# State-space layer followed by grouped attention over top-scoring routed tokens

A Trainium2 kernel in raw Bass, and a series of changes to it. Each change is traced through the code, then its result is given.

The kernel first runs a gated state-space layer in blocks of 512 tokens, then picks the top tokens per batch and group on VectorE, and then attends over the gathered rows for each of 4 groups and 8 batches. In `heads_of`, `scores(h)` multiplies queries and keys on TensorE, takes the exponential on ScalarE into `pf`, and splits it into a high and a low fp16 half in `ph`. `values(h)` multiplies those halves with the values, divides by the sum and writes the head's 64 columns of `ohl`, which `finish` transposes and projects. `done` and `landed` return a mark, a semaphore and a count, and `after` waits for marks. Most reused buffers are `Slot` objects whose `free` list holds the marks of their last readers.

## The inputs

The reference program's inputs, by name, type and shape:

~~~text
L0_attn_x: float32 [8, 1024, 512]
L0_attn_ln_w: float32 [512]
L0_attn_ln_b: float32 [512]
L0_attn_in_proj_w: float32 [2320, 512]
L0_attn_conv_w: float32 [1280, 4]
L0_attn_conv_b: float32 [1280]
L0_attn_A_log: float32 [16]
L0_attn_D: float32 [16]
L0_attn_dt_bias: float32 [16]
L0_attn_gamma: float32 [1024]
L0_attn_out_proj_w: float32 [512, 1024]
L0_ffn_w_qr: float32 [4, 512]
L0_ffn_w_kvr: float32 [4, 512]
L0_ffn_w_q: float32 [4, 512, 512]
L0_ffn_w_kv: float32 [4, 1024, 512]
L0_ffn_w_out: float32 [4, 512, 512]
L0_ffn_null_kv: float32 [2, 4, 8, 1, 64]
L0_ffn_null_token: float32 [1, 1, 512]
~~~

## The kernel

This version passes the check below. Parts that the changes do not touch are left out, as marked.

~~~python
from contextlib import ExitStack
import concourse.bass as bass
from concourse import mybir
from concourse.alu_op_type import AluOpType as ALU
ACT = mybir.ActivationFunctionType
AX = mybir.AxisListType
F32 = mybir.dt.float32
F16 = mybir.dt.float16
I32 = mybir.dt.int32
P = 128
NB, L, D = 8, 1024, 512
T = NB * L
KD = D // P
DI, NS, NH, HD = 1024, 128, 16, 64
CH = DI + 2 * NS
NCT = CH // P
KI = DI // P
TAPS = 4
BLK = 512
CK = BLK // P
NBLK = T // BLK
WC = DI + CH
G, NQ, NK, H, DH = 4, 512, 256, 8, 64
QT, KT = NQ // P, NK // P
NR = NB * 2 * G
NT = T // P
TPS = L // P
ROW = D + 2 * G
EPS = 1e-5
WS = 64.0
MS = 16.0
RES0 = P
C_ID, C_U, C_J, C_K, C_BASE, C_BATCH = 0, P, 2 * P, 2 * P + QT, 2 * P + QT + 1, 2 * P + QT + 2
C_N = C_BATCH + NB
class Engine:
    def __init__(self, eng, sem):
        self.eng, self.sem, self.n, self.seen = eng, sem, 0, {}
    def after(self, *marks):
        for m in marks:
            if m is None:
                continue
            if type(m) is list:
                self.after(*m)
                continue
            name, sem, value = m
            if self.seen.get(name, 0) < value:
                self.eng.wait_ge(sem, value)
                self.seen[name] = value
    def done(self, ins):
        self.n += 1
        ins.then_inc(self.sem, 1)
        return (id(self), self.sem, self.n)
class Slot:
    count = 0
    def __init__(self, t, sem=None):
        self.t, self.free, self.sem, self.n = t, [], sem, 0
    @property
    def free(self):
        return self._free
    @free.setter
    def free(self, marks):
        self._free = marks
        Slot.count += 1
        self.since = Slot.count
    def landed(self, dma):
        self.n += 16
        dma.then_inc(self.sem, 16)
        return (id(self), self.sem, self.n)
class Feed:
    def __init__(self, gen, total):
        self.gen, self.total, self.spent, self.live = gen, total, 0.0, True
    def to(self, share):
        while self.live and (share >= 1 or self.spent < share * self.total):
            try:
                self.spent += next(self.gen)
            except StopIteration:
                self.live = False
class Part:
    def __init__(self, feed, share):
        self.feed, self.share = feed, share
    def to(self, share):
        self.feed.to(min(share, 1) * self.share)
def weave(main, *feeds):
    while main.live:
        main.to(main.spent / main.total + 1e-6)
        for f in feeds:
            f.to(min(main.spent / main.total, 0.999))
    for f in feeds:
        f.to(1)
def program(nc, x, w_in, ln_w, ln_b, conv_w, conv_b, a_log, d_skip, dt_bias, gamma, w_out,
            w_route, wq, wkv, wo, null_k, null_v, null_tok, consts, out):
    ctx = ExitStack()
    with ctx:
        def sem(name):
            return ctx.enter_context(nc.semaphore(name))
        PE = Engine(nc.tensor, sem("pe_done"))
        V = Engine(nc.vector, sem("dve_done"))
        A = Engine(nc.scalar, sem("act_done"))
        Q = Engine(nc.gpsimd, sem("pool_done"))
        SP = Engine(nc.sync, sem("sp_done"))
        pe, ve, ac, po, sp = nc.tensor, nc.vector, nc.scalar, nc.gpsimd, nc.sync
        def scratch(name, shape, dt):
            return nc.dram_tensor(name, shape, dt, kind="Internal").ap()
        rows_d = scratch("rows", (T, ROW), F32)
        skip_d = scratch("skip", (T, D), F32)
        acc_d = scratch("acc", (T, D), F32)
        cum_d = scratch("cum", (NBLK, NH, BLK), F32)
        rank_d = scratch("rank", (NR, L), F16)
        res_d = [scratch(f"results{b}", (RES0 + G * NQ, D), F32) for b in range(NB)]
        pairs = [Slot(ctx.enter_context(nc.psum_tensor(f"pair{i}", [P, 1024], F32))) for i in range(2)]
        singles = [Slot(ctx.enter_context(nc.psum_tensor(f"bank{i}", [P, 512], F32))) for i in range(4)]
        pools = {"pair": pairs, "single": singles}
        def bank(kind):
            s = min((s for s in pools[kind] if s.free is not None), key=lambda s: s.since)
            PE.after(s.free)
            s.free = None
            return s
        def sb(stack, name, shape, dt):
            return stack.enter_context(nc.sbuf_tensor(name, shape, dt))
        cst = sb(ctx, "cst", [P, C_N], F32)
        id16 = sb(ctx, "id16", [P, P], F16)
        neghalf = sb(ctx, "neghalf", [P, CK], F32)
        logit = sb(ctx, "logit", [P, TPS, NB, 2 * G], F32)
        load_const, load_small, load_wout, load_null = (Slot(None, sem(f"s_load{i}")) for i in range(4))
# ... lines 125 to 134 left out
        with mam:
# ... lines 136 to 150 left out
            with prep:
# ... lines 152 to 160 left out
                CW = (WC + NH) // NC5
# ... lines 162 to 321 left out
            def front(i):
# ... lines 323 to 366 left out
                NW = 2 * G + NH
# ... lines 368 to 424 left out
                def silu(ct, c_):
                    A.after(c_.ready, xs.free if ct == 0 else None)
                    m_th = A.done(ac.activation(xs.t[:, ct, :], c_.t[:], ACT.Tanh))
                    V.after(m_th)
                    m_xs = V.done(ve.scalar_tensor_tensor(xs.t[:, ct, :], xs.t[:, ct, :], 1.0, c_.t[:], ALU.add, ALU.mult))
                    c_.free = [m_xs]
                    return m_xs
# ... lines 432 to 490 left out
                if i + 1 < NBLK:
                    yield from statistics(i + 1)
            norm_of, yT_of, yn_m = {}, {}, [None]
            bc.chunk = de.chunk = None
            def load_decay(ch):
                i, c = divmod(ch, CK)
                SP.after(bc.free, cum_marks[i])
                bc.chunk = ch
                bc.got = bc.landed(sp.dma_start(bc.t[:], cum_d[i][:, c * P:(c + 1) * P].partition_broadcast(P)))
            def load_skip(ch):
                sk = skipb[ch % 2]
                SP.after(sk.free, skip_marks[ch // CK])
                sk.got = sk.landed(sp.dma_start(sk.t[:], skip_d[ch * P:(ch + 1) * P, :]))
            def differences(ch):
                i, c = divmod(ch, CK)
                Q.after(bc.got, front_out[i][2] if i in front_out else None, de.free)
                de.chunk = ch
                de.got = Q.done(po.tensor_tensor(de.t[:], cum_t[i % 2].t[:, c, :].unsqueeze(2).to_broadcast([P, NH, P]),
                                                 bc.t[:], ALU.subtract))
            def square(ch):
                yf, m_y = norm_of[ch]
                A.after(m_y, yhl.free)
                yn_m[0] = A.done(ac.activation(yhl.t[:, 0, :], yf, ACT.Square, accum_out=yn[:, 0:1]))
            def root(ch):
                V.after(yn_m[0])
                m = V.done(ve.tensor_scalar(yn[:, 1:2], yn[:, 0:1], 1.0 / DI, EPS, ALU.mult, ALU.add))
                Q.after(m)
                yn_m[0] = Q.done(po.tensor_tensor(yn[:, 2:3], yn[:, 1:2], neghalf[:, 0:1], ALU.pow))
            def split_high(ch):
                A.after(yn_m[0])
                yn_m[0] = A.done(ac.activation(yhl.t[:, 0, :], norm_of[ch][0], ACT.Copy, scale=yn[:, 2:3]))
            def split_low(ch):
                V.after(yn_m[0])
                m_l = V.done(ve.scalar_tensor_tensor(yhl.t[:, 1, :], norm_of[ch][0], yn[:, 2:3], yhl.t[:, 0, :],
                                                     ALU.mult, ALU.subtract))
                yb.free = [yn_m[0], m_l]
                norm_of[ch] = m_l
            def turn_y(ch):
                PE.after(norm_of[ch])
                pt = bank("pair")
                pt16 = pt.t[:].bitcast(F16)
                for j in range(2 * KI):
                    ins = pe.transpose(pt16[:, j * P:(j + 1) * P], yhl.t[:, j // KI, (j % KI) * P:(j % KI + 1) * P], id16[:])
                m_t = PE.done(ins)
                yhl.free = [m_t]
                A.after(m_t, yT.free)
                m_yT = A.done(ac.copy(yT.t[:].bitcast(F32).rearrange("p j t -> p (j t)"), pt.t[:]))
                pt.free = [m_yT]
                yT_of[ch] = m_yT
# ... lines 540 to 559 left out
            def back(i):
# ... lines 561 to 565 left out
                for c in range(CK):
# ... lines 567 to 673 left out
                    if ch > 0:
                        yield from project(ch - 1)
                    if ch + 1 < NBLK * CK:
                        load_skip(ch + 1)
# ... lines 678 to 718 left out
        with top:
# ... lines 720 to 725 left out
            rk16 = sb(top, "rk16", [NR, L], F16)
            key = sb(top, "key", [NR, 4], I32)
            num = sb(top, "num", [NR, 4], F32)
            idx_f = sb(top, "idx_f", [P, TPS, NR], F32)
# ... lines 730 to 738 left out
            V.done(ve.memset(zero[:], 0.0))
            m = V.done(ve.memset(key[:], 0))
            found, cand, inv, ok = (key[:, j:j + 1] for j in range(4))
            val = num[:, 0:1]
            ks = cst[0:NR, C_K:C_K + 1]
            MIN = -2 ** 31
            def decode(src):
                m = V.done(ve.tensor_scalar(inv, src, 31, -1, ALU.arith_shift_right, ALU.bitwise_xor))
                V.after(m)
                m = V.done(ve.tensor_scalar(inv, inv, MIN, None, ALU.bitwise_or))
                V.after(m)
                m = V.done(ve.tensor_tensor(val.bitcast(I32), inv, src, ALU.bitwise_xor))
                V.after(m)
            for bit in range(31, -1, -1):
                V.after(m)
                m = V.done(ve.tensor_scalar(cand, found, MIN if bit == 31 else 1 << bit, None, ALU.bitwise_or))
                V.after(m)
                decode(cand)
                m = V.done(ve.tensor_scalar(junk[:], lg[:], val, 0.0, ALU.is_ge, ALU.add, accum_out=num[:, 1:2]))
                V.after(m)
                m = V.done(ve.tensor_tensor(ok, num[:, 1:2], ks, ALU.is_ge))
                V.after(m)
                m = V.done(ve.copy_predicated(found, ok, cand))
            V.after(m)
            decode(found)
            m = V.done(ve.tensor_scalar(gt[:], lg[:], val, 0.0, ALU.is_gt, ALU.add, accum_out=num[:, 1:2]))
            m2 = V.done(ve.tensor_scalar(eq[:], lg[:], val, None, ALU.is_equal))
            V.after(m2)
            m = V.done(ve.tensor_tensor(num[:, 2:3], ks, num[:, 1:2], ALU.subtract))
            m = V.done(ve.tensor_tensor_scan(rk[:], eq[:], zero[:], 0.0, ALU.add, ALU.add))
            V.after(m)
            m = V.done(ve.scalar_tensor_tensor(eq[:], rk[:], num[:, 2:3], eq[:], ALU.is_le, ALU.mult))
            V.after(m)
            m = V.done(ve.tensor_tensor(gt[:], gt[:], eq[:], ALU.add))
            V.after(m)
            m = V.done(ve.tensor_tensor_scan(rk[:], gt[:], zero[:], 0.0, ALU.add, ALU.add))
            V.after(m)
            m_rk = V.done(ve.tensor_copy(rk16[:], rk[:]))
            SP.after(m_rk)
            m_rank = s_rank.landed(sp.dma_start(rank_d, rk16[:]))
            m = V.done(ve.scalar_tensor_tensor(eq[:], rk[:], cst[0:NR, C_BASE:C_BASE + 1], gt[:], ALU.add, ALU.mult))
            V.after(m)
            PE.after(m)
            for c in range(TPS):
                bk = bank("single")
                pe.transpose(bk.t[:, 0:NR], eq[:, c * P:(c + 1) * P], cst[0:NR, C_ID:C_ID + NR])
                m = PE.done(pe.transpose(bk.t[:, NR:2 * NR], gt[:, c * P:(c + 1) * P], cst[0:NR, C_ID:C_ID + NR]))
                V.after(m)
                m_ix = V.done(ve.tensor_copy(idx_f[:, c, :], bk.t[:, 0:NR]))
                m = V.done(ve.tensor_copy(selt[:, c, :], bk.t[:, NR:2 * NR]))
                bk.free = [m]
            V.after(m)
            m = V.done(ve.tensor_reduce(cnt[:], selt[:].rearrange("p c (b j) -> p c b j", b=NB)[:, :, :, 0:G], AX.X, ALU.add))
            V.after(m)
            m = V.done(ve.tensor_scalar(none[:], cnt[:], 0.0, None, ALU.is_equal))
            V.after(m)
            idx0 = idx_f[:].rearrange("p c (b j) -> p c b j", b=NB)[:, :, :, 0]
            m = V.done(ve.tensor_tensor(idx0, idx0, none[:], ALU.add))
            V.after(m)
            V.done(ve.tensor_copy(idx_tok[:], idx_f[:]))
            m = V.done(ve.tensor_scalar(cnt[:], cnt[:], 1.0, None, ALU.max))
            V.after(m)
            m_cnt = V.done(ve.reciprocal(cnt[:], cnt[:]))
            top_end = [m_cnt, m_rank]
        for e in (PE, V, A, Q, SP):
            e.after(top_end)
        NW = 4 * D
        wts = [[Slot(sb(ctx, f"w{h}{i}", [P, KD, NW], F16)) for h in ("hi", "lo")] for i in range(2)]
        SC = 256
        wst = [Slot(sb(ctx, f"wst{i}", [P, KD, SC], F32), sem(f"s_wst{i}")) for i in range(2)]
        rbc = [Slot(sb(ctx, f"rbc{i}", [P, L], F16), sem(f"s_rbc{i}")) for i in range(2)]
        rjunk = sb(ctx, "rjunk", [P, L], F16)
        slot_f = sb(ctx, "slot_f", [P, QT + KT], F32)
        slot_i = [Slot(sb(ctx, f"slot_i{i}", [P, QT + KT], I32)) for i in range(2)]
        gat = [Slot(sb(ctx, f"gat{i}", [P, ROW], F32), sem(f"s_gat{i}")) for i in range(QT + KT)]
        kscore = Slot(sb(ctx, "kscore", [P, KT], F32))
        qscore = [Slot(sb(ctx, f"qscore{i}", [P, QT], F32)) for i in range(2)]
        xq = Slot(sb(ctx, "xq", [P, 2 * KD, NQ], F16))
        xk = Slot(sb(ctx, "xk", [P, 2 * KD, NK], F16))
        qa = [Slot(sb(ctx, f"qa{i}", [P, H, NQ], F16)) for i in range(2)]
        qb = [Slot(sb(ctx, f"qb{i}", [P, H, NQ], F16)) for i in range(1)]
        KW = NK + 2
        ka = [Slot(sb(ctx, f"ka{i}", [P, H, KW], F16)) for i in range(2)]
        kb = [Slot(sb(ctx, f"kb{i}", [P, H, NK], F16)) for i in range(2)]
        vhi = [Slot(sb(ctx, f"vhi{i}", [P, KT, H, DH + 1], F16)) for i in range(2)]
        vlo = [Slot(sb(ctx, f"vlo{i}", [P, KT, H, DH], F16)) for i in range(2)]
        nkf = [Slot(sb(ctx, f"nkf{i}", [DH, H], F32), sem(f"s_nkf{i}")) for i in range(2)]
        nkl = [Slot(sb(ctx, f"nkl{i}", [DH, 2, H], F16)) for i in range(2)]
        nvf = [Slot(sb(ctx, f"nvf{i}", [H, DH + 1], F32), sem(f"s_nvf{i}")) for i in range(2)]
        nvd = sb(ctx, "nvd", [H, H, DH + 1], F32)
        nvb = [Slot(sb(ctx, f"nvb{i}", [96, H, DH + 1], F16)) for i in range(2)]
        smx = sb(ctx, "smx", [P, QT, H], F32)
        snl = sb(ctx, "snl", [P, QT, H], F32)
        pnl = sb(ctx, "pnl", [P, QT, H], F32)
        pnm = sb(ctx, "pnm", [P, QT, 104], F16)
        pnT = sb(ctx, "pnT", [104, NQ], F16)
        pf = [Slot(sb(ctx, f"pf{i}", [P, KT, NQ], F32)) for i in range(2)]
        ph = [Slot(sb(ctx, f"ph{i}", [P, 2, KT, NQ], F16)) for i in range(2)]
        rden = sb(ctx, "rden", [P, H, QT], F32)
        of = [Slot(sb(ctx, f"of{i}", [P, QT, DH], F32)) for i in range(2)]
        ohl = Slot(sb(ctx, "ohl", [P, 2, QT, D], F16))
        oT = [Slot(sb(ctx, f"oT{i}", [P, 2 * KD, P], F16)) for i in range(2)]
        res = [Slot(sb(ctx, f"res{i}", [P, D], F32), sem(f"s_res{i}")) for i in range(2)]
        accb = [Slot(sb(ctx, f"accb{i}", [P, D], F32), sem(f"s_accb{i}")) for i in range(2)]
        stored = [Slot(None, sem(f"s_out{i}")) for i in range(2)]
        spare = [h.t[:].rearrange("p k n -> p (k n)").bitcast(F32) for h in wts[G % 2]]
        gres = [[Slot(spare[0][:, (i * G + g) * D:(i * G + g + 1) * D], sem(f"s_gres{i}{g}")) for g in range(G)]
                for i in range(2)]
        held = [spare[1][:, c * D:(c + 1) * D] for c in range(TPS)]
        SCALE = DH ** -0.5
        m = V.done(ve.memset(pnm[:], 0.0))
        for i in range(2):
            m = V.done(ve.memset(nvb[i].t[:], 0.0))
            m = V.done(ve.memset(vhi[i].t[:], 1.0))
            m = V.done(ve.tensor_scalar(kb[i].t[DH:DH + H, :, :],
                                        cst[0:H, C_ID:C_ID + H].unsqueeze(2).to_broadcast([H, H, NK]), MS, None, ALU.mult))
            m = V.done(ve.memset(nvf[i].t[:], 1.0))
        m_z = V.done(ve.memset(res[0].t[:], 0.0))
        zero_rows = Slot(None, sem("s_zero_rows"))
        SP.after(m_z)
        SP.after(load_null.landed(sp.dma_start(res[0].t[1:2, :], null_tok)))
        for b in range(NB):
            m_zero = zero_rows.landed(sp.dma_start(res_d[b][0:RES0, :], res[0].t[:]))
        res[0].free = [m_zero]
        for e in (PE, V, A, Q):
            e.after(m_z)
        res_marks = [m_zero]
        def split_weights(g):
            wh, wl = wts[g % 2]
            for n in range(NW // SC):
                s = wst[n % 2]
                c0_ = n * SC
                src = (wq[g][:, c0_:c0_ + SC] if c0_ < D else wkv[g][:, c0_ - D:c0_ - D + SC] if c0_ < 3 * D
                       else wo[g][:, c0_ - 3 * D:c0_ - 3 * D + SC])
                SP.after(s.free)
                got = s.landed(sp.dma_start(s.t[:], src.rearrange("(k p) n -> p k n", p=P)))
                cs = slice(n * SC, (n + 1) * SC)
                A.after(got, wh.free if n == 0 else None)
                m = A.done(ac.mul(wh.t[:, :, cs], s.t[:], WS))
                V.after(m, wl.free if n == 0 else None)
                for k in range(KD):
                    m = V.done(ve.scalar_tensor_tensor(wl.t[:, k, cs], s.t[:, k, :], WS, wh.t[:, k, cs], ALU.mult, ALU.subtract))
                s.free = [m]
                yield 1
            wl.ready = m
            nk, nv, nl, nb = nkf[g % 2], nvf[g % 2], nkl[g % 2], nvb[g % 2]
            SP.after(nk.free, nv.free)
            m_k = nk.landed(sp.dma_start(nk.t[:], null_k[g], allow_slow_non_contiguous=True))
            m_v = nv.landed(sp.dma_start(nv.t[:, 0:DH], null_v[g]))
            V.after(m_k, m_v, nl.free, nb.free)
            m = V.done(ve.tensor_copy(nl.t[:, 0, :], nk.t[:]))
            V.after(m)
            m = V.done(ve.tensor_tensor(nl.t[:, 1, :], nk.t[:], nl.t[:, 0, :], ALU.subtract))
            nk.free = [m]
            m = V.done(ve.tensor_tensor(nvd[:], nv.t[:].unsqueeze(1).to_broadcast([H, H, DH + 1]),
                                        cst[0:H, C_ID:C_ID + H].unsqueeze(2).to_broadcast([H, H, DH + 1]), ALU.mult))
            nv.free = [m]
            V.after(m)
            m = V.done(ve.tensor_copy(nb.t[0:H], nvd[:]))
            V.after(m)
            V.done(ve.tensor_copy(nb.t[32:32 + H], nvd[:]))
            m = V.done(ve.tensor_tensor(nb.t[64:64 + H], nvd[:], nb.t[0:H], ALU.subtract))
            nb.ready = m
            yield 1
        made = {}
        def route(n):
            g, b = divmod(n, NB)
            si = slot_i[n % 2]
            for kind, r, nt, off in (("q", b * 2 * G + g, QT, 0), ("k", b * 2 * G + G + g, KT, QT)):
                s = rbc[0 if kind == "q" else 1]
                SP.after(s.free)
                got = s.landed(sp.dma_start(s.t[:], rank_d[r].partition_broadcast(P)))
                yield 0.1
                V.after(got)
                for j in range(nt):
                    m = V.done(ve.tensor_scalar(rjunk[:], s.t[:], cst[:, C_J + j:C_J + j + 1], 0.0, ALU.is_le, ALU.add,
                                                accum_out=slot_f[:, off + j:off + j + 1]))
                    V.after(m)
                s.free = [m]
            V.after(si.free)
            m_si = V.done(ve.tensor_scalar(si.t[:], slot_f[:], float(b * L), None, ALU.add))
            yield 0.1
            got = []
            for j in range(QT + KT):
                t = gat[j]
                Q.after(m_si, t.free)
# ... lines 925 to 932 left out
        def turn_rows(n):
            g, u = n // NB, n % 2
            for j in range(QT + KT):
                t = gat[j]
                g16 = t.t[:].bitcast(F16)
# ... lines 938 to 957 left out
        def prepare(n):
# ... lines 959 to 966 left out
            def low_queries(e, bk, m_a):
                V.after(m_a)
                for a in range(2):
                    m_q = V.done(ve.scalar_tensor_tensor(qa_.t[DH:P, 2 * e + a, :], bk.t[a * DH:(a + 1) * DH, :], 1.0 / WS,
                                                         qa_.t[0:DH, 2 * e + a, :], ALU.mult, ALU.subtract))
                bk.free = [m_q]
                return m_q
# ... lines 974 to 993 left out
            def low_keys(e2, bk, m_a):
                V.after(m_a, kb_.free if e2 == 0 else None)
                for a in range(2):
                    src = bk.t[a * DH:(a + 1) * DH, :].rearrange("p (e t) -> p e t", e=2)
                    hs = slice(4 * e2 + a, 4 * e2 + a + 3, 2)
                    m_kb = V.done(ve.scalar_tensor_tensor(kb_.t[0:DH, hs, :], src, 1.0 / WS, ka_.t[0:DH, hs, 0:NK],
                                                          ALU.mult, ALU.subtract))
                bk.free = [m_kb]
                return m_kb
# ... lines 1003 to 1029 left out
            V.done(ve.tensor_copy(ka_.t[0:DH, :, NK], nl.t[:, 0, :]))
            m_nk = V.done(ve.tensor_copy(ka_.t[DH:P, :, NK], nl.t[:, 0, :]))
            for j in range(KT):
                bk = bank("single")
                n_ = 0
                for k in range(KD):
                    for ha, w in ((0, wh), (0, wl), (1, wh)):
                        ins = pe.matmul(bk.t[:], xk.t[:, ha * KD + k, j * P:(j + 1) * P], w.t[:, k, 2 * D:3 * D],
                                        start=n_ == 0, stop=n_ == 3 * KD - 1)
                        n_ += 1
                m_mm = PE.done(ins)
                src = bk.t[:].rearrange("p (h d) -> p h d", h=H)
                vsc = kscore.t[:, j:j + 1]
                A.after(m_mm, m_qs, vh.free if j == 0 else None)
                m = A.done(ac.activation(vh.t[:, j, :, 0:DH], src, ACT.Copy, scale=vsc))
                yield 2.6
                V.after(m, vl.free if j == 0 else None)
                m_v = V.done(ve.scalar_tensor_tensor(vl.t[:, j, :, :], src, vsc, vh.t[:, j, :, 0:DH], ALU.mult, ALU.subtract))
                bk.free = [m_v]
            kscore.free = [m, m_v]
            xk.free = [m_mm]
            made[n] = (m_q, m_kb, m_k2, m_nk, m_v, m_qs)
        def maxima(n):
            u = n % 2
            qa_, ka_ = qa[u], ka[u]
            nl, qb_ = nkl[n // NB % 2], qb[0]
            PE.after(*made[n])
            V.after(qb_.free, made[n][0])
            V.done(ve.tensor_copy(qb_.t[0:DH], qa_.t[0:DH]))
            for qt in range(QT):
                qs = slice(qt * P, (qt + 1) * P)
                for h2 in range(H // 2):
                    bk = bank("pair")
                    for a in range(2):
                        h = 2 * h2 + a
                        pe.matmul(bk.t[:, a * 512:a * 512 + NK + 1], qa_.t[:, h, qs], ka_.t[:, h, 0:NK + 1], start=True, stop=False,
                                  skip_group_check=True)
                        ins = pe.matmul(bk.t[:, a * 512 + NK:a * 512 + NK + 1], qa_.t[0:DH, h, qs], nl.t[:, 1, h:h + 1],
                                        start=False, stop=True, skip_group_check=True)
                    m = PE.done(ins)
                    sc = bk.t[:].rearrange("p (a t) -> p a t", a=2)
                    V.after(m)
                    m_mx = V.done(ve.tensor_reduce(smx[:, qt, 2 * h2:2 * h2 + 2], sc[:, :, 0:NK + 1], AX.X, ALU.max))
                    m_sn = V.done(ve.tensor_copy(snl[:, qt, 2 * h2:2 * h2 + 2], sc[:, :, NK]))
                    bk.free = [m_sn]
                    yield 0.25
            shift = pnm[:, :, 96:96 + H]
            V.after(m_sn)
            m = V.done(ve.tensor_scalar(shift, smx[:], -1.0 / MS, None, ALU.mult))
            V.after(m)
            m = V.done(ve.scalar_tensor_tensor(pnl[:], shift, MS, snl[:], ALU.mult, ALU.add))
            A.after(m)
            m = A.done(ac.activation(pnl[:], pnl[:], ACT.Exp, scale=SCALE))
            V.after(m)
            m = V.done(ve.tensor_copy(pnm[:, :, 0:H], pnl[:]))
            V.after(m)
            V.done(ve.tensor_copy(pnm[:, :, 64:64 + H], pnl[:]))
            m = V.done(ve.tensor_tensor(pnm[:, :, 32:32 + H], pnl[:], pnm[:, :, 0:H], ALU.subtract))
            yield 1.5
            PE.after(m)
            bk = bank("single")
            b16 = bk.t[:].bitcast(F16)
            for qt in range(QT):
                ins = pe.transpose(b16[0:104, qt * P:(qt + 1) * P], pnm[:, qt, :], id16[:])
            m = PE.done(ins)
            V.after(m)
            m_pT = V.done(ve.tensor_copy(pnT[:], b16[0:104, 0:NQ]))
            bk.free = [m_pT]
            V.after(m_pT)
            m_qb = [V.done(ve.tensor_copy(qb_.t[DH:DH + H, h], pnT[96:96 + H, :])) for h in range(H)]
            turned[n] = (m_qb, m_pT)
            yield 0.2
        turned = {}
        def heads_of(n):
            g, b = divmod(n, NB)
            u = n % 2
            qa_, ka_, kb_, vh, vl = qa[u], ka[u], kb[u], vhi[u], vlo[u]
            nb, qb_ = nvb[g % 2], qb[0]
            m_qb, m_pT = turned[n]
            def scores(h):
                PE.after(m_qb[h])
                bk = bank("pair")
                for j in range(KT):
                    o = bk.t[:, j * NQ:(j + 1) * NQ]
                    pe.matmul(o, ka_.t[:, h, j * P:(j + 1) * P], qa_.t[:, h, :], start=True, stop=False)
                    ins = pe.matmul(o, kb_.t[0:DH + H, h, j * P:(j + 1) * P], qb_.t[0:DH + H, h, :], start=False, stop=True)
                m_s = PE.done(ins)
                f, p_ = pf[h % 2], ph[h % 2]
                A.after(m_s, f.free)
                m = A.done(ac.activation(f.t[:].rearrange("p k q -> p (k q)"), bk.t[:], ACT.Exp, scale=SCALE))
                bk.free = [m]
                A.after(m, p_.free)
                m_h = A.done(ac.copy(p_.t[:, 0], f.t[:]))
                m_l = []
                for j, E, e in ((0, V, ve), (1, Q, po)):
                    E.after(m_h)
                    m_l.append(E.done(e.tensor_tensor(p_.t[:, 1, j], f.t[:, j], p_.t[:, 0, j], ALU.subtract)))
                f.free = m_l
                return m_s, m_l
            def values(h, m_l):
                p_ = ph[h % 2]
                PE.after(m_l, m_pT, nb.ready)
                bk = bank("single")
                for qt in range(QT):
                    qs = slice(qt * P, (qt + 1) * P)
                    o = bk.t[:, qt * (DH + 1):(qt + 1) * (DH + 1)]
                    pe.matmul(o, pnT[0:96, qs], nb.t[:, h, :], start=True, stop=False, skip_group_check=True)
                    for j in range(KT):
                        pe.matmul(o, p_.t[:, 0, j, qs], vh.t[:, j, h, :], start=False, stop=False, skip_group_check=True)
                        pe.matmul(o[:, 0:DH], p_.t[:, 0, j, qs], vl.t[:, j, h, :], start=False, stop=False, skip_group_check=True)
                        ins = pe.matmul(o, p_.t[:, 1, j, qs], vh.t[:, j, h, :], start=False, stop=j == KT - 1, skip_group_check=True)
                m = PE.done(ins)
                p_.free = [m]
                o3 = bk.t[:, 0:QT * (DH + 1)].rearrange("p (q d) -> p q d", q=QT)
                V.after(m)
                m1 = V.done(ve.reciprocal(rden[:, h, :], o3[:, :, DH]))
                V.after(m1)
                m1 = V.done(ve.tensor_tensor(rden[:, h, :], rden[:, h, :], qscore[u].t[:], ALU.mult))
                f = of[h % 2]
                V.after(m1, f.free)
                m1 = V.done(ve.tensor_tensor(f.t[:], o3[:, :, 0:DH], rden[:, h, :].unsqueeze(2).to_broadcast([P, QT, DH]), ALU.mult))
                bk.free = [m1]
                A.after(m1, ohl.free if h == 0 else None)
                m2 = A.done(ac.copy(ohl.t[:, 0, :, h * DH:(h + 1) * DH], f.t[:]))
                Q.after(m2)
                m2 = Q.done(po.tensor_tensor(ohl.t[:, 1, :, h * DH:(h + 1) * DH], f.t[:],
                                             ohl.t[:, 0, :, h * DH:(h + 1) * DH], ALU.subtract))
                f.free = [m2]
                return m, m1, m2
            wait = []
            for h in range(H + 1):
                if h < H:
                    wait.append(scores(h))
                    yield 0.85
                if h >= 1:
                    m_pv, m_on, m_ohl = values(h - 1, wait[h - 1][1])
                    yield 0.76
            m_s = wait[-1][0]
            qa_.free = [m_s]
            qb_.free = [m_s]
            ka_.free = [m_s]
            kb_.free = [m_s]
            vh.free = [m_pv]
            vl.free = [m_pv]
            qscore[u].free = [m_on]
            if b == NB - 1:
                nkl[g % 2].free = [m_pv]
                nvb[g % 2].free = [m_pv]
            ohl.ready = m_ohl
        def finish(n):
            g, b = divmod(n, NB)
            wh, wl = wts[g % 2]
            PE.after(ohl.ready)
            for qt in range(QT + 1):
                if qt < QT:
                    bk = bank("single")
                    b16 = bk.t[:].bitcast(F16)
                    for j in range(2 * KD):
                        ins = pe.transpose(b16[:, j * P:(j + 1) * P], ohl.t[:, j // KD, qt, (j % KD) * P:(j % KD + 1) * P], id16[:])
                    m = PE.done(ins)
                    if qt == QT - 1:
                        ohl.free = [m]
                    o_ = oT[qt % 2]
                    A.after(m, o_.free)
                    o_.ready = A.done(ac.copy(o_.t[:].bitcast(F32).rearrange("p j t -> p (j t)"), bk.t[:]))
                    bk.free = [o_.ready]
                    yield 0.43
                if qt == 0:
                    continue
                qt -= 1
                o_ = oT[qt % 2]
                PE.after(o_.ready)
                bk = bank("single")
                n_ = 0
                for k in range(KD):
                    for ha, w in ((0, wh), (0, wl), (1, wh)):
                        ins = pe.matmul(bk.t[:], o_.t[:, ha * KD + k, :], w.t[:, k, 3 * D:4 * D], start=n_ == 0, stop=n_ == 3 * KD - 1)
                        n_ += 1
                    if k == KD // 2 - 1:
                        yield 1.3
                m = PE.done(ins)
                o_.free = [m]
                r_ = res[qt % 2]
                A.after(m, r_.free)
                m1 = A.done(ac.mul(r_.t[:], bk.t[:], 1.0 / WS))
                bk.free = [m1]
                SP.after(m1)
                r0 = RES0 + g * NQ + qt * P
                m2 = r_.landed(sp.dma_start(res_d[b][r0:r0 + P, :], r_.t[:]))
                r_.free = [m2]
                last[qt % 2] = m2
                yield 1.3
            if b == NB - 1:
                wh.free = [m]
                wl.free = [m]
        last = [m_zero, m_zero]
        def fetch(b, s, c, g, ready=G):
            Q.after(s.free, *last, [w.free for w in wts[G % 2]])
            s.got = s.landed(po.indirect_dma_start(
                s.t, None, res_d[b][0:RES0 + ready * NQ, :], bass.IndirectOffsetOnAxis(ap=idx_tok[:, c, b * 2 * G + g:b * 2 * G + g + 1], axis=0)))
        def load_acc(b, c):
            a_ = accb[c % 2]
            SP.after(a_.free)
            r0 = (b * TPS + c) * P
            a_.got = a_.landed(sp.dma_start(a_.t[:], acc_d[r0:r0 + P, :]))
        def store_out(b, c, total, m):
            a_, o_ = accb[c % 2], stored[c % 2]
            V.after(a_.got, m)
            m = V.done(ve.scalar_tensor_tensor(a_.t[:], total, cnt[:, c, b:b + 1], a_.t[:], ALU.mult, ALU.add))
            SP.after(m)
            r0 = (b * TPS + c) * P
            o_.got = o_.landed(sp.dma_start(out[r0:r0 + P, :], a_.t[:]))
            a_.free = [o_.got]
            return m
        def combine(b):
            for c in range(TPS + 1):
                if c < TPS:
                    for g in range(G):
                        fetch(b, gres[c % 2][g], c, g)
                        if g == 1:
                            yield 1
                    load_acc(b, c)
                if c > 0:
# ... lines 1253 to 1278 left out
        def combine_held(b):
            rows = [gres[c // G][c % G] for c in range(TPS)]
            for c in range(TPS):
                fetch(b, rows[c], c, G - 1)
            for c in range(TPS):
                load_acc(b, c)
                V.after(rows[c].got)
                m = V.done(ve.tensor_tensor(held[c], held[c], rows[c].t, ALU.add))
                rows[c].free = [store_out(b, c, held[c], m)]
# ... lines 1288 to 1310 left out
def kernel(L0_attn_x, L0_attn_ln_w, L0_attn_ln_b, L0_attn_in_proj_w, L0_attn_conv_w, L0_attn_conv_b,
           L0_attn_A_log, L0_attn_D, L0_attn_dt_bias, L0_attn_gamma, L0_attn_out_proj_w, L0_ffn_w_qr,
           L0_ffn_w_kvr, L0_ffn_w_q, L0_ffn_w_kv, L0_ffn_w_out, L0_ffn_null_kv, L0_ffn_null_token):
    import numpy as np
    import concourse.bacc as bacc
    from concourse.bass_utils import run_bass_kernel_spmd
    c = np.zeros((P, C_N), np.float32)
    c[:, C_ID:C_ID + P] = np.eye(P)
# ... lines 1319 to 1321 left out
    for r in range(NR):
        b, j = divmod(r, 2 * G)
        c[r, C_K] = NQ if j < G else NK
        c[r, C_BASE] = RES0 + j * NQ - 1 if j < G else 0.0
    a = np.asarray
    arrays = {
# ... lines 1328 to 1349 left out
    for name, v in arrays.items():
        v = np.ascontiguousarray(v)
        feeds[name] = v
        args.append(nc.dram_tensor(name, v.shape, mybir.dt.from_np(v.dtype), kind="ExternalInput").ap())
    out = nc.dram_tensor("y", (T, D), F32, kind="ExternalOutput").ap()
# ... lines 1355 to 1358 left out
~~~

## The check

Each version is built for the chip and then run in the instruction-level simulator with its race detector on. The run must end, and the outputs must be finite and agree with the reference within bounds. A version can fail by a data race (a PSUM bank conflict among them), a semaphore race, a deadlock, NaN or inf, wrong values, a read of memory that it has not written, or a refusal by the build. The simulator fills memory that was never written with NaN and refuses most reads of bytes that still belong to an earlier tile.

## Change 1, to the kernel above

~~~diff
--- before.py
+++ after.py
@@ -30,6 +30,7 @@
 WS = 64.0
 MS = 16.0
 RES0 = P
+LAG = 2
 C_ID, C_U, C_J, C_K, C_BASE, C_BATCH = 0, P, 2 * P, 2 * P + QT, 2 * P + QT + 1, 2 * P + QT + 2
 C_N = C_BATCH + NB
 class Engine:
@@ -833,7 +834,7 @@
         pnm = sb(ctx, "pnm", [P, QT, 104], F16)
         pnT = sb(ctx, "pnT", [104, NQ], F16)
         pf = [Slot(sb(ctx, f"pf{i}", [P, KT, NQ], F32)) for i in range(2)]
-        ph = [Slot(sb(ctx, f"ph{i}", [P, 2, KT, NQ], F16)) for i in range(2)]
+        ph = [Slot(sb(ctx, f"ph{i}", [P, 2, KT, NQ], F16)) for i in range(LAG + 1)]
         rden = sb(ctx, "rden", [P, H, QT], F32)
         of = [Slot(sb(ctx, f"of{i}", [P, QT, DH], F32)) for i in range(2)]
         ohl = Slot(sb(ctx, "ohl", [P, 2, QT, D], F16))
@@ -1114,7 +1115,7 @@
                     pe.matmul(o, ka_.t[:, h, j * P:(j + 1) * P], qa_.t[:, h, :], start=True, stop=False)
                     ins = pe.matmul(o, kb_.t[0:DH + H, h, j * P:(j + 1) * P], qb_.t[0:DH + H, h, :], start=False, stop=True)
                 m_s = PE.done(ins)
-                f, p_ = pf[h % 2], ph[h % 2]
+                f, p_ = pf[h % 2], ph[h % (LAG + 1)]
                 A.after(m_s, f.free)
                 m = A.done(ac.activation(f.t[:].rearrange("p k q -> p (k q)"), bk.t[:], ACT.Exp, scale=SCALE))
                 bk.free = [m]
@@ -1127,7 +1128,7 @@
                 f.free = m_l
                 return m_s, m_l
             def values(h, m_l):
-                p_ = ph[h % 2]
+                p_ = ph[h % (LAG + 1)]
                 PE.after(m_l, m_pT, nb.ready)
                 bk = bank("single")
                 for qt in range(QT):
@@ -1161,8 +1162,8 @@
                 if h < H:
                     wait.append(scores(h))
                     yield 0.85
-                if h >= 1:
-                    m_pv, m_on, m_ohl = values(h - 1, wait[h - 1][1])
+                if h >= LAG:
+                    m_pv, m_on, m_ohl = values(h - LAG, wait[h - LAG][1])
                     yield 0.76
             m_s = wait[-1][0]
             qa_.free = [m_s]
~~~

The change adds LAG = 2, gives ph three buffers that scores and values index by h % (LAG + 1), and makes values trail scores by two heads, in a loop over range(H + 1). Two things are to be checked: whether p_.free covers the last read of a ph buffer before scores rewrites it, and whether values runs for all H heads before ohl.ready is set.

`values(h)` reads `ph[h % 3]` and stores `p_.free = [m]`, the mark of its last matmul. `scores(h)` rewrites the buffer that `values(h - 3)` read, a call issued in trip h - 1. The ACT copy stands behind `A.after(m, p_.free)`, and both subtractions wait for `m_h`. Matmuls complete in program order, as the Trainium skill's page "TensorE: Matmul & The Clock Gate" states, so the mark covers every read and the first place holds.

`range(H + 1)` gives trips 0 to 8, and `h >= LAG` admits trips 2 to 8, so `values` runs for heads 0 to 6 only. Head 7 is scored, but no `values` call writes columns 448 to 511 of either half of `ohl`.

`ohl.ready` carries head 6's mark, so `finish` goes on. Its transposes j = 3 and j = 7 read columns 384 to 511 into a "single" bank, which ACT copies as fp32 words. The 64 columns hold NaN fill or foreign bits of earlier tensors; paired into fp32 words, such bits can form all-ones exponents, which read as NaN or inf.

Verdict: it produces NaN or inf.

Result: the version produced NaN or inf.

~~~text
NonfiniteError: bank2 has 15 nan elements, 0.02288818359375%
~~~

## Change 2, to the kernel above

~~~diff
--- before.py
+++ after.py
@@ -30,6 +30,7 @@
 WS = 64.0
 MS = 16.0
 RES0 = P
+LAG = 2
 C_ID, C_U, C_J, C_K, C_BASE, C_BATCH = 0, P, 2 * P, 2 * P + QT, 2 * P + QT + 1, 2 * P + QT + 2
 C_N = C_BATCH + NB
 class Engine:
@@ -833,7 +834,7 @@
         pnm = sb(ctx, "pnm", [P, QT, 104], F16)
         pnT = sb(ctx, "pnT", [104, NQ], F16)
         pf = [Slot(sb(ctx, f"pf{i}", [P, KT, NQ], F32)) for i in range(2)]
-        ph = [Slot(sb(ctx, f"ph{i}", [P, 2, KT, NQ], F16)) for i in range(2)]
+        ph = [Slot(sb(ctx, f"ph{i}", [P, 2, KT, NQ], F16)) for i in range(LAG + 1)]
         rden = sb(ctx, "rden", [P, H, QT], F32)
         of = [Slot(sb(ctx, f"of{i}", [P, QT, DH], F32)) for i in range(2)]
         ohl = Slot(sb(ctx, "ohl", [P, 2, QT, D], F16))
@@ -1114,7 +1115,7 @@
                     pe.matmul(o, ka_.t[:, h, j * P:(j + 1) * P], qa_.t[:, h, :], start=True, stop=False)
                     ins = pe.matmul(o, kb_.t[0:DH + H, h, j * P:(j + 1) * P], qb_.t[0:DH + H, h, :], start=False, stop=True)
                 m_s = PE.done(ins)
-                f, p_ = pf[h % 2], ph[h % 2]
+                f, p_ = pf[h % 2], ph[h % (LAG + 1)]
                 A.after(m_s, f.free)
                 m = A.done(ac.activation(f.t[:].rearrange("p k q -> p (k q)"), bk.t[:], ACT.Exp, scale=SCALE))
                 bk.free = [m]
@@ -1127,7 +1128,7 @@
                 f.free = m_l
                 return m_s, m_l
             def values(h, m_l):
-                p_ = ph[h % 2]
+                p_ = ph[h % (LAG + 1)]
                 PE.after(m_l, m_pT, nb.ready)
                 bk = bank("single")
                 for qt in range(QT):
@@ -1157,12 +1158,12 @@
                 f.free = [m2]
                 return m, m1, m2
             wait = []
-            for h in range(H + 1):
+            for h in range(H + LAG):
                 if h < H:
                     wait.append(scores(h))
                     yield 0.85
-                if h >= 1:
-                    m_pv, m_on, m_ohl = values(h - 1, wait[h - 1][1])
+                if h >= LAG:
+                    m_pv, m_on, m_ohl = values(h - LAG, wait[h - LAG][1])
                     yield 0.76
             m_s = wait[-1][0]
             qa_.free = [m_s]
~~~

The change adds LAG = 2, indexes three ph buffers by h % (LAG + 1) in scores and values, and runs values two heads behind scores over range(H + LAG). Two things are to be checked: whether scores(h) waits on the p_.free that values(h - 3) set for the same buffer, and whether the marks stored after the loop cover the last reads of vh, vl and qscore.

Both `scores` and `values` take `ph[h % (LAG + 1)]`, so a head keeps one of three buffers. From trip 3 on, `scores(h)` rewrites the buffer of head h - 3. `values(h - 3)` was issued in trip h - 1 and left `p_.free = [m]`, the mark of its last matmul. Matmuls complete in program order (the Trainium skill, "TensorE: Matmul & The Clock Gate"), so that mark stands for all its reads. `A.after(m, p_.free)` precedes the ACT copy, and the subtractions on V and Q wait for `m_h`, so both halves are ordered.

`range(H + LAG)` gives trips 0 to 9, and `values` runs in trips 2 to 9 for heads 0 to 7, each with its own `wait[h - LAG][1]`. Thus `m_pv` marks head 7's last matmul, which no read of `vh` or `vl` follows. `m_on` is a V mark issued after `V.after(m1, f.free)` on head 7's multiplication by `qscore[u].t[:]`. `m_s` is head 7's score mark. The buffers end with the marks of heads 6, 7 and 5.

Verdict: it passes the check.

Result: the version passed the check.

## Change 3, on top of change 2

~~~diff
--- before.py
+++ after.py
@@ -1158,12 +1158,12 @@
                 f.free = [m2]
                 return m, m1, m2
             wait = []
-            for h in range(H + LAG):
+            for h in range(H + 1):
                 if h < H:
                     wait.append(scores(h))
                     yield 0.85
-                if h >= LAG:
-                    m_pv, m_on, m_ohl = values(h - LAG, wait[h - LAG][1])
+                if h >= 1:
+                    m_pv, m_on, m_ohl = values(h - 1, wait[h - 1][1])
                     yield 0.76
             m_s = wait[-1][0]
             qa_.free = [m_s]
~~~

The change returns the loop in heads_of to range(H + 1) with values one head behind scores, while ph keeps LAG + 1 buffers indexed by h % (LAG + 1). Two things are to be checked: whether values gets the m_l and the ph buffer of the head it computes, and whether p_.free is current when scores reuses a buffer, also from one heads_of to the next.

In trip h the call is now `values(h - 1, wait[h - 1][1])`. `wait` is a new list in each `heads_of` and gains one entry per `scores`, so entry h - 1 holds the V and Q subtraction marks of head h - 1. Both functions index `ph[h % (LAG + 1)]`, so the buffer is the one that head's `scores` filled. Trips 0 to 8 call `values` in trips 1 to 8, which are all heads 0 to 7.

`scores(h)` rewrites the buffer of head h - 3. With the shorter distance `values(h - 3)` is issued in trip h - 2, so its `p_.free = [m]` is set before trip h begins. PE completes matmuls in order (the Trainium skill, "TensorE: Matmul & The Clock Gate"), so `m` covers every read, and `A.after(m, p_.free)` precedes the copy.

After trip 8, `ph[0]`, `ph[1]` and `ph[2]` carry the marks of heads 6, 7 and 5. These lists live in the `Slot` objects, so the next `scores(0)`, `scores(1)` and `scores(2)` wait for exactly those readers, although 8 is no multiple of 3.

Verdict: it passes the check.

Result: the version passed the check.
